# A change to a kernel

A Trainium2 kernel in raw Bass. Each change is traced through the code before it is run; then its result is given, and at the end why.

## The inputs

From the reference program:

~~~python
kernel_name = 'mk_adaln_d1_jaxref_r4_a360af'
_drawn_inputs = setup_inputs
def setup_inputs(seed: int=0):
    np.random.seed(seed)
    _w = jnp.asarray
    def _L0_attn_setup():
        import jax, jax.numpy as jnp
        import numpy as np
        EPS = 1e-15
        HEAD_DIM = 32
        PAD_VAL = 1.0
        key = jax.random.key(seed)
        k1, k2, k3, k4 = jax.random.split(key, 4)
        B, N, C = (2, 1024, 512)
        s = 1.0 / np.sqrt(C).astype(np.float32)
        x = jax.random.normal(k1, (B, N, C), jnp.float32)
        w_qkv = jax.random.normal(k2, (3 * C, C), jnp.float32) * s
        w_proj = jax.random.normal(k3, (C, C), jnp.float32) * s
        b_proj = jax.random.normal(k4, (C,), jnp.float32) * 0.01
        return {'x': x, 'w_qkv': w_qkv, 'w_proj': w_proj, 'b_proj': b_proj}
    _L0_attn_in = _L0_attn_setup()
    def _L0_ffn_setup():
        import jax, jax.numpy as jnp
        import numpy as np
        E = 8
        K = 2
        DIM = 512
        INTER = 352
        N_SHARED = 2
        STD = 0.02
        key = jax.random.key(seed)
        ks = jax.random.split(key, 9)
        B, S = (2, 512)
        return {'x': jax.random.normal(ks[0], (B, S, DIM), dtype=jnp.float32), 'gate_w': jax.random.normal(ks[1], (E, DIM), dtype=jnp.float32) * STD, 'router_bias': jnp.zeros((E,), dtype=jnp.float32), 'W1': jax.random.normal(ks[2], (E, DIM, INTER), dtype=jnp.float32) * STD, 'W3': jax.random.normal(ks[3], (E, DIM, INTER), dtype=jnp.float32) * STD, 'W2': jax.random.normal(ks[4], (E, INTER, DIM), dtype=jnp.float32) * STD, 'sw1': jax.random.normal(ks[5], (N_SHARED * INTER, DIM), dtype=jnp.float32) * STD, 'sw3': jax.random.normal(ks[6], (N_SHARED * INTER, DIM), dtype=jnp.float32) * STD, 'sw2': jax.random.normal(ks[7], (DIM, N_SHARED * INTER), dtype=jnp.float32) * STD}
    _L0_ffn_in = _L0_ffn_setup()
    _L0_c = _w((lambda *s: np.random.randn(*s).astype(np.float32) * 0.05)(4, 512))
    _L0_wmod = _w((lambda *s: np.random.randn(*s).astype(np.float32) * 0.05)(512, 6 * 512) * 512 ** (-0.5))
    _d = {'L0_attn_x': _L0_attn_in['x'], 'L0_attn_w_qkv': _L0_attn_in['w_qkv'], 'L0_attn_w_proj': _L0_attn_in['w_proj'], 'L0_attn_b_proj': _L0_attn_in['b_proj'], 'L0_ffn_gate_w': _L0_ffn_in['gate_w'], 'L0_ffn_router_bias': _L0_ffn_in['router_bias'], 'L0_ffn_W1': _L0_ffn_in['W1'], 'L0_ffn_W3': _L0_ffn_in['W3'], 'L0_ffn_W2': _L0_ffn_in['W2'], 'L0_ffn_sw1': _L0_ffn_in['sw1'], 'L0_ffn_sw3': _L0_ffn_in['sw3'], 'L0_ffn_sw2': _L0_ffn_in['sw2'], 'L0_c': _L0_c, 'L0_wmod': _L0_wmod}
    _x0 = _d['L0_attn_x']
    _d['L0_attn_x'] = jax.random.normal(jax.random.fold_in(jax.random.key(seed), 1), (4, 1024, 512), dtype=_x0.dtype)
    del _x0
    return _d
def setup_inputs(seed=0):
    import zlib
    import numpy as np
    out = dict(_drawn_inputs(seed))
    spreads = {'L0_ffn_router_bias': (0.0, 0.8)}
    factors = {'L0_attn_w_qkv': 5.444,
     'L0_attn_w_proj': 5.11,
     'L0_attn_b_proj': 8.0,
     'L0_ffn_gate_w': 8.0,
     'L0_ffn_W1': 7.974,
     'L0_ffn_W3': 7.808,
     'L0_ffn_W2': 7.806,
     'L0_ffn_sw1': 4.003,
     'L0_ffn_sw3': 3.918,
     'L0_ffn_sw2': 3.91,
     'L0_c': 2.848,
     'L0_wmod': 2.84}
    for name, (base, spread) in spreads.items():
        noise = np.random.default_rng([zlib.crc32(name.encode()), seed]).standard_normal(out[name].shape)
        drawn = base * np.exp(spread * noise) if base else spread * noise
        out[name] = jnp.asarray(drawn.astype(out[name].dtype))
    for name, factor in factors.items():
        out[name] = (out[name] * factor).astype(out[name].dtype)
    return out
~~~

## The kernel

This version passes the check below. Parts that the changes do not touch are left out, as marked.

~~~python
from contextlib import ExitStack
import concourse.bass as bass
from concourse import mybir
F32 = mybir.dt.float32
F16 = mybir.dt.float16
I32 = mybir.dt.int32
U32 = mybir.dt.uint32
ALU = mybir.AluOpType
ACT = mybir.ActivationFunctionType
AX = mybir.AxisListType
P = 128
B, N, C = 4, 1024, 512
HEAD = 32
T = B * N
TILES = T // P
BT = N // P
KC = C // P
E, TOP = 8, 2
INTER = 352
# ... lines 20 to 27 left out
VKW = P + 4
# ... lines 29 to 31 left out
GAB, SB, CB = range(3)
UP_COLS = KC * 2 * SHARED
SH_COLS = UP_COLS + SH_TILES * C
PIECE = SH_COLS // TILES
LAG = BT + 1
TAIL = LAG + 3
STEPS_PER_SLOT = 2
TAIL_STEPS = STEPS_PER_SLOT * TAIL
CHUNKS = TILES // 2
EARLY_STEPS = SH_TILES * CHUNKS
X_RING, QT_RING, HT_RING, XR_RING, X2_RING, H2T_RING, STAGE_RING, W_RING = 4, 10, 3, 2, 3, 3, 6, 4
G_RING, GB_RING, Y_RING = 4, 3, 3
# ... lines 44 to 48 left out
SPLITS_LAST = {-2: (5,), -1: (7, 8, 9)}
PAIR_RING = 4
TURNS_FROM = TAIL_STEPS + 11
# ... lines 52 to 64 stand in the diff
    if count > 0:
        eng.wait_ge(sem, count)
def ring_use(i, ring):
    return 16 * (i // ring + 1)
def ring_uses(total, j, ring):
    return 16 * len(range(j, total, ring))
# ... lines 71 to 75 left out
def rows_of(dram, i):
    return dram[i * P:(i + 1) * P, :]
# ... lines 78 to 89 left out
def w_turn(q):
    if q < TAIL_STEPS:
        return range(q // 2, q // 2 + 1) if q % 2 else range(0)
# ... lines 93 to 98 stand in the diff
    return q >= SH_TILES and q % SH_TILES == 1
def list_turn(q):
    return range(q - TURNS_FROM, q - TURNS_FROM + 1) if tile(q - TURNS_FROM) else range(0)
def step_width(j):
    return P if j < SH_TILES - 1 else SH_HALF
def sync_program(nc, m, sp):
# ... lines 105 to 143 left out
    def load_rows_f(b):
        at_least(sp, m.h_done, 8 * b - 8)
        for r, src in ((SA, m.mod_d[b, 0:C]), (CA, m.mod_d[b, C:2 * C])):
            sp.dma_start(m.rows_f[:, b % 2, r, :], src.partition_broadcast(P)).then_inc(m.rows_f_loaded[b % 2], 16)
# ... lines 148 to 155 stand in the diff
        at_least(sp, m.wp_lo, p - 1)
        sp.dma_start(m.wp_raw[:, p % 2, :], m.wproj_t[k * P:(k + 1) * P, :]).then_inc(m.wp_loaded[p % 2], 16)
# ... lines 158 to 165 left out
    def shared_step(q):
# ... lines 167 to 169 left out
        if j == 2 and n == 1:
            sp.wait_ge(m.s_gb_loaded, 48)
            sp.dma_start(m.out[T:T + P, :], m.s_gb[:, 0, :]).then_inc(m.spare_stored, 16)
        if j == 4 and n in (BT // 2 + 1, BT + 1):
# ... lines 174 to 180 stand in the diff
        sp.dma_start(m.wmod[:, k, 0:2 * C], m.wmod_d[k * P:(k + 1) * P, 0:2 * C]).then_inc(m.wmod_loaded[k], 16)
    for n in range(KC):
        sp.dma_start(m.stage[:, n, :], m.pieces[n][0]).then_inc(m.stage_loaded[n], 16)
    load_x(1)
    load_x(2)
    for s in range(-3, TILES + TAIL):
        t = s - LAG
# ... lines 188 to 193 stand in the diff
        store_x2(t - 2)
# ... lines 195 to 222 stand in the diff
        turn_h2(t - 2)
        if s == TILES:
# ... lines 225 to 231 stand in the diff
                shared_step(STEPS_PER_SLOT * (s - TILES) + r)
    for q in range(TAIL_STEPS, EARLY_STEPS):
        shared_step(q)
    def turn_g(t):
        if t < SLOT_TILES:
            if t == 2:
                sp.wait_ge(m.up_done, EARLY_STEPS - SH_TILES)
            sp.wait_ge(m.gathered[t % G_RING], ring_use(t, G_RING))
            at_least(sp, m.h3_done, t - G_RING + 1)
            sp.dma_start_transpose(m.xt[t % G_RING][:, :, :], m.g[t % G_RING][:, :]).then_inc(m.xt_loaded[t % G_RING], 16)
# ... lines 242 to 245 left out
def gpsimd_program(nc, m, pool):
# ... lines 247 to 256 left out
    def shift(i):
        if tile(i):
            pool.wait_ge(m.scaled, i + 1)
            at_least(pool, m.h_lo, i - 1)
            pool.tensor_tensor(m.h[:, i % 2, :], m.cen[:, i % 2, :], m.rows_f[:, (i // BT) % 2, SA, :], ALU.add).then_inc(m.h_done, 1)
# ... lines 262 to 265 left out
    def shift2(t):
        if tile(t):
            pool.wait_ge(m.scaled2, t + 1)
            at_least(pool, m.h2_lo, t - 1)
            pool.tensor_tensor(m.h2[:, t % 2, :], m.cen2[:, t % 2, :], m.rows_b[:, (t // BT) % 2, SB, :], ALU.add).then_inc(m.h2_done, 1)
    def add_bias(t):
        if tile(t):
            if t % BT == 0:
                pool.wait_ge(m.rows_b_loaded[(t // BT) % 2], 64 * (t // BT // 2 + 1))
            pool.wait_ge(m.xr_loaded[t % XR_RING], ring_use(t, XR_RING))
            at_least(pool, m.x2_done, t - 1)
            pool.tensor_tensor(m.xg[:, t % 2, :], m.xr[:, t % XR_RING, :], m.rows_b[:, (t // BT) % 2, GAB, :], ALU.add).then_inc(m.xg_done, 1)
# ... lines 278 to 281 left out
    def wp_scale(b, k):
        p = KC * b + k
        if k == 0:
            pool.wait_ge(m.rows_b_loaded[b % 2], 64 * (b // 2 + 1))
        pool.wait_ge(m.wp_loaded[p % 2], ring_use(p, 2))
        pool.tensor_tensor(m.wp_raw[:, p % 2, :], m.wp_raw[:, p % 2, :], m.rows_ga[:, :], ALU.mult).then_inc(m.wp_mul, 1)
    def add_shared(n):
        for u in range(2):
# ... lines 290 to 292 left out
            pool.indirect_dma_start(m.out, bass.IndirectOffsetOnAxis(ap=m.row_no[:, t:t + 1], axis=0), m.s_sum[:, u, :], None,
                                    compute_op=ALU.add).then_inc(m.shared_added[u], 16)
# ... lines 295 to 297 left out
    for s in range(-3, TILES + TAIL):
        t = s - LAG
        if s == 0:
            step(pool.memset(m.ident[:, :], 0.0))
            step(pool.affine_select(out=m.ident[:, :], in_=m.ident[:, :], compare_op=ALU.not_equal, fill=1.0,
# ... lines 303 to 305 left out
        if s == 2:
            step(pool.memset(m.heads[:, :], VK_SCALE))
            step(pool.affine_select(out=m.heads[:, :], in_=m.heads[:, :], compare_op=ALU.is_ge, fill=0.0,
                                    base=0, pattern=[[-HEAD, 4]], channel_multiplier=1))
            step(pool.affine_select(out=m.heads[:, :], in_=m.heads[:, :], compare_op=ALU.is_ge, fill=0.0,
                                    base=HEAD - 1, pattern=[[HEAD, 4]], channel_multiplier=-1))
            step(pool.tensor_copy(m.head_mask[:, :].rearrange("p (h e) -> p h e", h=4),
                                  m.heads[:, :].unsqueeze(2).to_broadcast([P, 4, HEAD])))
        shift(s + 2)
# ... lines 315 to 327 stand in the diff
            for q in range(STEPS_PER_SLOT * (s - TILES), STEPS_PER_SLOT * (s - TILES + 1)):
                if add_due(q):
# ... lines 330 to 344 left out
    pool.tensor_copy(m.values[:, :, :, 0], m.token_no[:, :].unsqueeze(1).to_broadcast([P, TOP, TILES])).then_inc(m.r_consts, 1)
    pool.iota(m.spare_row[:, :], [[1, 1]], base=T, channel_multiplier=1, allow_small_or_imprecise_dtypes=True).then_inc(m.r_consts, 1)
    def gather(t):
        if t < SLOT_TILES:
            r = t % G_RING
            at_least(pool, m.xt_loaded[r], 16 * (t // G_RING))
            pool.indirect_dma_start(m.g[r][:, :], None, m.h2_d,
                                    bass.IndirectOffsetOnAxis(ap=m.slot_token[:, t:t + 1], axis=0)).then_inc(m.gathered[r], 16)
# ... lines 353 to 358 left out
    def scatter(t):
        pool.wait_ge(m.ey_ready, t + 1)
        at_least(pool, m.scattered, 16 * t)
        pool.indirect_dma_start(m.out, bass.IndirectOffsetOnAxis(ap=m.slot_row[:, t:t + 1], axis=0), m.y[:, t % Y_RING, :], None,
                                compute_op=ALU.add).then_inc(m.scattered, 16)
    for q in range(TAIL_STEPS, EARLY_STEPS):
# ... lines 365 to 368 left out
    gather(0)
    gather(1)
    pool.wait_ge(m.s_t1_done, 3 * BT)
    gather_gate(0)
    pool.wait_ge(m.at_lo, EARLY_STEPS)
    gather(2)
# ... lines 375 to 387 stand in the diff
    def stats(i):
        if tile(i):
# ... lines 390 to 395 left out
            v.tensor_scalar(m.rstd[:, i % 4, :], m.mv[:, i % 4, 1:2], LN_EPS, None, ALU.add).then_inc(m.stat, 1)
    def centre(i):
        if tile(i):
# ... lines 399 to 402 left out
            v.scalar_tensor_tensor(out=m.cen[:, i % 2, :], in0=m.xb[:, i % X_RING, :], scalar=m.mv[:, i % 4, 0:1],
                                   in1=m.rows_f[:, (i // BT) % 2, CA, :], op0=ALU.subtract, op1=ALU.mult).then_inc(m.cen_done, 1)
# ... lines 405 to 423 left out
    def key_value_sums(b):
# ... lines 425 to 428 left out
        for j in range(2):
            v.tensor_tensor(m.vk_tmp[:, 2 * j:2 * j + 2, 0:P], m.ps_vk[j][:, :, 0:P],
                            m.head_mask[:, :].unsqueeze(1).to_broadcast([P, 2, P]), ALU.mult).then_inc(m.vk_part, 1)
            v.tensor_tensor(m.vk_tmp[:, 2 * j:2 * j + 2, P:VKW], m.heads[:, :].unsqueeze(1).to_broadcast([P, 2, 4]),
                            m.ps_vk[j][:, :, P:P + 1].to_broadcast([P, 2, 4]), ALU.mult).then_inc(m.vk_part, 1)
# ... lines 434 to 436 left out
    def sh_low(i):
        if tile(i):
            v.wait_ge(m.s_hi, i + 1)
            cols = slice(i * PIECE, (i + 1) * PIECE)
            v.scalar_tensor_tensor(out=m.sh[:, 1, cols], in0=m.sstage[:, i % 2, :], scalar=SCALE, in1=m.sh[:, 0, cols],
                                   op0=ALU.mult, op1=ALU.subtract).then_inc(m.s_lo, 1)
    def divide(t):
        if tile(t):
            v.wait_ge(m.o_done, t + 1)
            v.tensor_scalar(m.den[:, :, :, :], m.ps_o[:, :, 0:2 * VKW].rearrange("p b (g n) -> p b g n", g=2)[:, :, :, P:VKW],
                            DEN_EPS, None, ALU.add).then_inc(m.div, 1)
# ... lines 448 to 473 left out
    def centre2(t):
        if tile(t):
            if t % BT == 0:
                v.wait_ge(m.rows_b_loaded[(t // BT) % 2], 64 * (t // BT // 2 + 1))
            v.wait_ge(m.stat2, 3 * t + 2)
            at_least(v, m.h2_done, t - 1)
            v.scalar_tensor_tensor(out=m.cen2[:, t % 2, :], in0=m.x2[:, t % X2_RING, :], scalar=m.mv2[:, t % 2, 0:1],
                                   in1=m.rows_b[:, (t // BT) % 2, CB, :], op0=ALU.subtract, op1=ALU.mult).then_inc(m.cen2_done, 1)
# ... lines 482 to 485 left out
    def wp_low(b, k):
        p = KC * b + k
        v.wait_ge(m.wp_hi, p + 1)
        v.scalar_tensor_tensor(out=m.wproj[:, b % 2, k, 1, :], in0=m.wp_raw[:, p % 2, :], scalar=SCALE, in1=m.wproj[:, b % 2, k, 0, :],
                               op0=ALU.mult, op1=ALU.subtract).then_inc(m.wp_lo, 1)
    def split_low(n):
        dst = m.pieces[n][1]
        v.wait_ge(m.stage_hi, n + 1)
        v.scalar_tensor_tensor(out=dst[:, 1, :], in0=m.stage[:, n % STAGE_RING, :], scalar=SCALE, in1=dst[:, 0, :],
                               op0=ALU.mult, op1=ALU.subtract).then_inc(m.stage_lo, 1)
    def multiply(q):
        n, j = q // SH_TILES, q % SH_TILES
        v.wait_ge(m.silu, q + 1)
        if j < SH_TILES - 1:
            v.scalar_tensor_tensor(out=m.s_act[:, q % 2, :], in0=m.ps_h[j % 3][:, 1, :], scalar=1.0 / SCALE,
                                   in1=m.s_act[:, q % 2, :], op0=ALU.mult, op1=ALU.mult).then_inc(m.act_done, 1)
        else:
            v.wait_ge(m.h3c_done, n + 1)
            v.tensor_tensor(m.s_act[0:SH_HALF, q % 2, :], m.s_h3c[0:SH_HALF, :], m.s_act[0:SH_HALF, q % 2, :], ALU.mult).then_inc(m.act_done, 1)
# ... lines 505 to 513 left out
    def add(n):
        for u in range(2):
            i, t = 2 * n + u, 2 * n + u
            v.wait_ge(m.sy_done, i + 1)
            if n == 0:
                v.wait_ge(m.s_gb_loaded, 48)
            if n in (BT, BT + BT // 2):
                v.wait_ge(m.s_gb_loaded, 64 if n == BT else 80)
            at_least(v, m.shared_added[u], 16 * n)
            v.scalar_tensor_tensor(out=m.s_sum[:, u, :], in0=m.ps_sy[u][:, 0:C], scalar=1.0 / SCALE, in1=m.s_gb[:, (t // BT) % 2, :],
                                   op0=ALU.mult, op1=ALU.mult).then_inc(m.s_t1_done, 1)
    def w_low(p):
        _, dst, rows, cols = w_piece(m, p)
        v.wait_ge(m.w_hi, p + 1)
        v.scalar_tensor_tensor(out=dst[:, 1, :], in0=m.w_stage[0:rows, p % W_RING, 0:cols], scalar=SCALE, in1=dst[:, 0, :],
                               op0=ALU.mult, op1=ALU.subtract).then_inc(m.w_lo, 1)
    mod_steps = 0
    def mod_step(instruction):
        nonlocal mod_steps
# ... lines 533 to 550 stand in the diff
            v.wait_ge(m.silu_done, 1)
            for k in range(KC):
                v.tensor_copy(m.sct_rep[:, k, :], m.sct[:, k, 0:1].to_broadcast([P, P])).then_inc(m.rep_done, 1)
        if s == -2:
            v.wait_ge(m.bc_done, 2)
            v.tensor_scalar(m.rows_f[:, 0, CA, :], m.ps_o[:, 1, :], 1.0, None, ALU.add).then_inc(m.row0_done, 1)
            v.wait_ge(m.row0_done, 2)
# ... lines 558 to 568 left out
        if s == 1:
            v.wait_ge(m.stage_hi, len(m.pieces) + 1)
            v.scalar_tensor_tensor(out=m.gate[:, :, E:2 * E], in0=m.gstage[:, :, :], scalar=SCALE, in1=m.gate[:, :, 0:E],
                                   op0=ALU.mult, op1=ALU.subtract).then_inc(m.stage_lo, 1)
# ... lines 573 to 585 left out
        if s == 0:
            v.wait_ge(m.mod_done, 2)
            v.tensor_scalar(m.mod[:, C:2 * C], m.ps_o[0:B, 0, :], 1.0, None, ALU.add).then_inc(m.mod_copied, 1)
        if s < TILES:
            divide(t)
        if s >= TILES:
            multiply(q + 1)
            low(q)
            if add_due(q + 1):
                add((q + 1) // SH_TILES - 1)
        residual(t - 1)
        stats2(t - 1)
        if 0 < s <= TILES and s % BT == 0:
# ... lines 599 to 612 stand in the diff
    steps = 0
    def step(instruction):
        nonlocal steps
# ... lines 616 to 618 left out
    def sum_logits():
        v.wait_ge(m.l_ready, TILES)
        v.tensor_tensor(m.logits[:, :, 0:E], m.logits[:, :, 0:E], m.logits[:, :, E:2 * E], ALU.add).then_inc(m.logits_ready, 1)
    def bias_scores():
        v.wait_ge(m.scores_ready, 1)
        v.wait_ge(m.r_consts, PICKED)
        step(v.tensor_tensor(m.sel[:, :, :], m.scores[:, :, :], m.bias[:, :].unsqueeze(1).to_broadcast([P, TILES, E]), ALU.add))
# ... lines 626 to 637 left out
    def pick_second():
        pick(1)
        v.tensor_tensor(m.both[:, :, :], m.choice[:, 0, :, :], m.choice[:, 1, :, :], ALU.add).then_inc(m.both_ready, 1)
# ... lines 641 to 654 left out
    run = m.run
# ... lines 656 to 751 left out
def scalar_program(nc, m, act):
# ... lines 753 to 804 left out
    def wp_high(b, k):
        p = KC * b + k
        act.wait_ge(m.wp_mul, p + 1)
        if k == 0:
            at_least(act, m.y_done, 8 * b - 8)
        act.activation(m.wproj[:, b % 2, k, 0, :], m.wp_raw[:, p % 2, :], ACT.Copy, scale=SCALE).then_inc(m.wp_hi, 1)
# ... lines 811 to 838 left out
    def w_load(p):
        if p < E * WP:
            at_least(act, m.w_lo, p - W_RING + 1)
            src, _, rows, cols = w_piece(m, p)
            act.dma_start(m.w_stage[0:rows, p % W_RING, 0:cols], src).then_inc(m.w_loaded[p % W_RING], 16)
# ... lines 844 to 849 left out
    def w_high(p):
        _, dst, rows, cols = w_piece(m, p)
# ... lines 852 to 858 left out
        act.activation(dst[:, 0, :], staged, ACT.Copy, scale=SCALE).then_inc(m.w_hi, 1)
# ... lines 860 to 863 left out
    act.wait_ge(m.c_loaded, 16)
    act.activation(m.sct[:, :, :], m.ct[:, :, :], ACT.Silu).then_inc(m.silu_done, 1)
    act.wait_ge(m.wmod_loaded[KC - 1], 16)
# ... lines 867 to 870 left out
    for s in range(-3, TILES + TAIL):
        t = s - LAG
        if s == -2:
            act.wait_ge(m.bc_done, 1)
            act.activation(m.rows_f[:, 0, SA, :], m.ps_o[:, 0, :], ACT.Copy).then_inc(m.row0_done, 1)
# ... lines 876 to 884 left out
        if s == 1:
            act.wait_ge(m.c_loaded, 48)
            act.activation(m.gate[:, :, 0:E], m.gstage[:, :, :], ACT.Copy, scale=SCALE).then_inc(m.stage_hi, 1)
# ... lines 888 to 891 left out
        for n in SPLITS_LAST.get(s, ()):
# ... lines 893 to 895 left out
        if s == -2:
            load_stage(STAGE_RING + 2)
            load_stage(STAGE_RING + 3)
        v_high(s)
# ... lines 900 to 926 stand in the diff
        if s >= TILES:
            q = STEPS_PER_SLOT * (s - TILES)
# ... lines 929 to 957 left out
    def e_high(t):
        act.wait_ge(m.at_done, t + 1)
        at_least(act, m.ey_done, t - 1)
        act.activation(m.at[:, t % 2, 0, :, :], m.ps_a[:, :, :], ACT.Copy).then_inc(m.e_at_hi, 1)
# ... lines 962 to 966 left out
def tensor_program(nc, m, pe):
    def project_k(i):
        if tile(i):
# ... lines 970 to 973 left out
            for k in range(KC):
                mm = split_matmul(nc, m.ps_k[:, :], (m.ht[:, i % HT_RING, k, :], m.ht[:, i % HT_RING, KC + k, :]),
                                  (m.wqkv[:, k, 0, C:2 * C], m.wqkv[:, k, 1, C:2 * C]), k == 0, k == KC - 1)
            mm.then_inc(m.k_done, 1)
    def project_v(i):
        if tile(i):
# ... lines 980 to 982 left out
            for k in range(KC):
                mm = split_matmul(nc, m.ps_v[:, :], (m.ht[:, i % HT_RING, k, :], m.ht[:, i % HT_RING, KC + k, :]),
                                  (m.wqkv[:, k, 0, 2 * C:3 * C], m.wqkv[:, k, 1, 2 * C:3 * C]), k == 0, k == KC - 1)
            mm.then_inc(m.v_done, 1)
    def project_q(i):
        if tile(i):
# ... lines 989 to 991 left out
            for g in range(GRP):
                for k in range(KC):
                    mm = split_matmul(nc, m.ps_q[:, g, :], (m.wqkv[:, k, 0, g * P:(g + 1) * P], m.wqkv[:, k, 1, g * P:(g + 1) * P]),
                                      (m.ht[:, i % HT_RING, k, :], m.ht[:, i % HT_RING, KC + k, :]), k == 0, k == KC - 1)
            mm.then_inc(m.q_done, 1)
    def sum_keys_values(i):
        if tile(i):
# ... lines 999 to 1005 left out
            for g in range(GRP):
                cols = slice(g * P, (g + 1) * P)
# ... lines 1008 to 1012 left out
                mm = nc.tensor.matmul(out, kl, vh, start=False, stop=c == BT - 1, skip_group_check=True)
            mm.then_inc(m.vk_done, 1)
    def attend(t):
        if tile(t):
# ... lines 1017 to 1021 left out
            for g in range(GRP):
                mm = split_matmul(nc, m.ps_o[:, g // 2, (g % 2) * VKW:(g % 2 + 1) * VKW], (m.qt[:, t % QT_RING, 0, g, :], m.qt[:, t % QT_RING, 1, g, :]),
                                  (m.vk[:, b % 2, 0, g, :], m.vk[:, b % 2, 1, g, :]), True, True)
            mm.then_inc(m.o_done, 1)
    def project_out(t):
        if tile(t):
# ... lines 1028 to 1031 left out
            for k in range(KC):
                mm = split_matmul(nc, m.ps_y[:, :], (m.ot[:, t % 2, k, :], m.ot[:, t % 2, KC + k, :]),
                                  (m.wproj[:, b % 2, k, 0, :], m.wproj[:, b % 2, k, 1, :]), k == 0, k == KC - 1)
            mm.then_inc(m.y_done, 1)
    def logits(t):
        if tile(t):
# ... lines 1038 to 1040 left out
            for k in range(KC):
                nc.tensor.matmul(m.ps_l[:, :], m.h2t[:, t % H2T_RING, k, :], m.gate[:, k, :], start=k == 0, stop=False, skip_group_check=True)
                mm = nc.tensor.matmul(m.ps_l[:, 0:E], m.h2t[:, t % H2T_RING, KC + k, :], m.gate[:, k, 0:E], start=False, stop=k == KC - 1, skip_group_check=True)
# ... lines 1044 to 1066 stand in the diff
            pe.wait_ge(m.s_ht_loaded[n % 2], 2 * ring_use(n, 2))
        at_least(pe, m.act_done, q - 2)
        if q == 2:
            pe.wait_ge(m.q_lo, TILES)
        for part in range(2 if j < SH_TILES - 1 else 1):
            for k in range(KC):
                lo = k * 2 * SHARED + (2 * j + part) * P
                mm = split_matmul(nc, m.ps_h[j % 3][:, part, :].rearrange("p (t n) -> p t n", t=2),
                                  (m.sh[:, 0, lo:lo + P], m.sh[:, 1, lo:lo + P]),
                                  (m.s_ht[:, n % 2, :, k, :], m.s_ht[:, n % 2, :, KC + k, :]), k == 0, k == KC - 1)
        mm.then_inc(m.up_done, 1)
# ... lines 1078 to 1096 left out
    for k in range(KC):
        pe.wait_ge(m.wmod_loaded[k], 16)
        for r in (0, 1):
            mm = nc.tensor.matmul(m.ps_o[:, r, :], m.sct_rep[:, k, :], m.wmod[:, k, r * C:(r + 1) * C], start=k == 0, stop=k == KC - 1)
            if k == KC - 1:
                mm.then_inc(m.bc_done, 1)
    modulate(0)
    pe.wait_ge(m.row0_done, 2)
    modulate(1)
    for s in range(TILES + TAIL):
# ... lines 1107 to 1114 left out
            down(q // SH_TILES - 1)
        project_q(s)
# ... lines 1117 to 1126 stand in the diff
                down((q + 1) // SH_TILES - 1)
            project_out(t - 1)
# ... lines 1129 to 1135 stand in the diff
                nc.tensor.matmul(m.ps_r[:, part, :], lhs[:, :], m.both[:, :, :].rearrange("p t e -> p (t e)"),
# ... lines 1137 to 1143 stand in the diff
                                 m.tile_is[:, t % PAIR_RING, k, :, :].rearrange("p t n -> p (t n)"),
                                 start=t == 0 and k == 0, stop=t == TILES - 1 and k == TOP - 1, skip_group_check=True).then_inc(m.pair_used, 1)
    def expert_of(t):
        return pe.value_load(m.eid[0:1, t:t + 1], min_val=0, max_val=E - 1)
    def e_up(t):
        expert = expert_of(t)
        pe.wait_ge(m.xt_loaded[t % G_RING], ring_use(t, G_RING))
        for which, ps, done in ((0, m.ps_h1, m.h1_done), (1, m.ps_h3, m.h3_done)):
            at_least(pe, m.e_act, t)
            cols = slice(which * INTER, (which + 1) * INTER)
            for k in range(KC):
                mm = split_matmul(nc, ps[:, 0:INTER], (m.xt[t % G_RING][:, k, :], m.xt[t % G_RING][:, KC + k, :]),
                                  (m.w13[:, bass.ds(expert, 1), k, 0, cols].rearrange("p o n -> p (o n)"),
                                   m.w13[:, bass.ds(expert, 1), k, 1, cols].rearrange("p o n -> p (o n)")), k == 0, k == KC - 1)
            mm.then_inc(done, 1)
    def e_turn(t):
        pe.wait_ge(m.e_act, t + 1)
        at_least(pe, m.e_at_lo, t)
        for k in range(IT):
            mm = nc.tensor.transpose(m.ps_a[:, k, :], m.a[:, t % 2, k * P:(k + 1) * P], m.ident[:, :])
        mm.then_inc(m.at_done, 1)
    def e_down(t):
# ... lines 1166 to 1168 left out
        for k in range(IT):
            w = min(P, INTER - k * P)
            mm = split_matmul(nc, m.ps_ey[:, 0:C], (m.at[0:w, t % 2, 0, k, :], m.at[0:w, t % 2, 1, k, :]),
                              (m.w2[0:w, bass.ds(expert, 1), k, 0, :].rearrange("p o n -> p (o n)"),
                               m.w2[0:w, bass.ds(expert, 1), k, 1, :].rearrange("p o n -> p (o n)")), k == 0, k == IT - 1)
        mm.then_inc(m.ey_done, 1)
# ... lines 1175 to 1188 left out
def place_buffers(nc, m):
    def region(start, end):
        at = start
        def sb(name, shape, dt):
            nonlocal at
            size = 4
            for n in shape[1:]:
                size = size * n
            size = size if dt != F16 else size // 2
            t = nc.alloc_sbuf_tensor_at(name, shape, dt, offset=at)
            at += (size + 31) // 32 * 32
            assert at <= end, (name, at, end)
            return t
# ... lines 1202 to 1211 left out
    sb = region(FIRST, KEPT)
    m.ident = sb("ident", [P, P], F32)
# ... lines 1214 to 1227 left out
    m.sct = sb("sct", [P, KC, B], F32)
# ... lines 1229 to 1236 left out
    sb = region(SHARED_AT, BACK_AT)
# ... lines 1238 to 1247 left out
    sb = region(BACK_AT, END)
# ... lines 1249 to 1254 left out
    m.rows_ga = sb("rows_ga", [P, C], F32)
# ... lines 1256 to 1263 left out
    m.ol = sb("ol", [P, 2, 2, C], F16)
    m.ot = sb("ot", [P, 2, 2 * KC, P], F16)
# ... lines 1266 to 1277 stand in the diff
    m.s_ht = sb("s_ht", [P, 2, 2, 2 * KC, P], F16)
    m.s_gb = sb("s_gb", [P, 2, C], F32)
# ... lines 1280 to 1283 left out
    sb = region(W_STAGE_AT, W_AT)
    m.w_stage = sb("w_stage", [P, W_RING, C], F32)
    sb = region(W_AT, W_END)
# ... lines 1287 to 1289 left out
    sb = region(NAMES_AT, W_END)
# ... lines 1291 to 1294 left out
    m.before = sb("before", [P, P], F16)
# ... lines 1296 to 1298 left out
    m.run = sb("run", [P, E, TILES], F32)
# ... lines 1300 to 1321 left out
    sb = region(NAMES_AT, W_END)
# ... lines 1323 to 1326 left out
    sb = region(NAMES_AT + 2 * TILES * E * 4, W_END)
# ... lines 1328 to 1331 left out
    m.g = [(first, first, second, second)[j](f"g{j}", [P, 2 * C], F16) for j in range(G_RING)]
    m.xt = [(first, first, third, third)[j](f"xt{j}", [P, 2 * KC, P], F16) for j in range(G_RING)]
    m.gbr = [region(at, at + 2048)(f"gbr{j}", [P, C], F32) for j, at in enumerate((GATE_AT, ACT_AT, T1_AT))]
    m.y = region(AT_AT, AT_AT + 6144)("y", [P, Y_RING, C], F32)
    sb = region(W_END, END)
    m.a = sb("a", [P, 2, IT * P], F32)
    m.at = sb("at", [P, 2, 2, IT, P], F16)
def name_semaphores(m, sem):
    def ring(name, n):
# ... lines 1341 to 1347 stand in the diff
    m.x_loaded, m.s_loaded, m.ht_loaded = ring("x_loaded", X_RING), ring("s_loaded", 2), ring("ht_loaded", HT_RING)
    m.rows_f_loaded, m.rows_b_loaded, m.wp_loaded = ring("rows_f_loaded", 2), ring("rows_b_loaded", 2), ring("wp_loaded", 2)
# ... lines 1350 to 1355 left out
    m.xr_loaded, m.ot_loaded, m.h2t_loaded = ring("xr_loaded", XR_RING), ring("ot_loaded", 2), ring("h2t_loaded", H2T_RING)
    m.x2_stored, m.hl2_stored, m.h2t_stored = ring("x2_stored", X2_RING), ring("hl2_stored", 2), ring("h2t_stored", H2T_RING)
# ... lines 1358 to 1362 left out
    m.s_gb_loaded, m.up_done, m.silu, m.h3c_done = sem("s_gb_loaded"), sem("up_done"), sem("silu"), sem("h3c_done")
# ... lines 1364 to 1368 left out
    m.w_loaded, m.w_hi, m.w_lo = ring("w_loaded", W_RING), sem("w_hi"), sem("w_lo")
    m.gathered, m.xt_loaded, m.gbr_loaded = ring("gathered", G_RING), ring("xt_loaded", G_RING), ring("gbr_loaded", GB_RING)
# ... lines 1371 to 1374 left out
def adaln_block(nc, x, wqkv_t, wproj_t, b_proj, gate_t, router_bias, w1_d, w3_d, w2_d, sh_flat, c_t, wmod_d, out):
    m = Parts()
    m.x, m.wqkv_t, m.wproj_t, m.b_proj, m.gate_t, m.router_bias = x, wqkv_t, wproj_t, b_proj, gate_t, router_bias
    m.w1_d, m.w3_d, m.w2_d, m.sh_flat, m.c_t, m.wmod_d, m.out = w1_d, w3_d, w2_d, sh_flat, c_t, wmod_d, out
# ... lines 1379 to 1385 stand in the diff
        def ps(name, shape):
            return ctx.enter_context(nc.psum_tensor(name, shape, F32))
        bank_k, bank_v, bank_q = ps("ps_kh", [P, C]), ps("ps_vh", [P, C]), ps("ps_qh", [P, C])
        bank_s = [ps(f"ps_vs{j}", [P, C]) for j in range(2)]
        bank_o, bank_y = ps("ps_o", [P, 2, C]), ps("ps_y", [P, C])
        m.ps_k, m.ps_v, m.ps_q = bank_k, bank_v, bank_q[:, :].rearrange("p (g n) -> p g n", g=GRP)
# ... lines 1392 to 1400 stand in the diff
        m.ps_list = bank_o[:, 1, 0:LISTED * SLOT_TILES].rearrange("p (t n) -> p t n", n=LISTED)
        m.ps_h1, m.ps_h3 = bank_o[:, 0, :], bank_o[:, 1, :]
        m.ps_a = bank_y[:, 0:IT * P].rearrange("p (k n) -> p k n", k=IT)
# ... lines 1404 to 1421 left out
def kernel(L0_attn_x, L0_attn_w_qkv, L0_attn_w_proj, L0_attn_b_proj, L0_ffn_gate_w, L0_ffn_router_bias, L0_ffn_W1,
           L0_ffn_W3, L0_ffn_W2, L0_ffn_sw1, L0_ffn_sw3, L0_ffn_sw2, L0_c, L0_wmod):
    import numpy as np
    import concourse.bacc as bacc
    from concourse.bass_utils import run_bass_kernel_spmd as run
    def t(a):
        return np.ascontiguousarray(np.asarray(a).T)
    sw1, sw3, sw2 = t(L0_ffn_sw1), t(L0_ffn_sw3), t(L0_ffn_sw2)
    turns = [w[:, j * P:(j + 1) * P] for j in range(SH_TILES) for w in (sw1, sw3)]
    up = np.concatenate(turns, axis=1).reshape(KC, P, 2 * SHARED).transpose(1, 0, 2).reshape(P, -1)
    down = np.zeros((SH_TILES * P, C), sw2.dtype)
    down[:SHARED] = sw2
    down[SHARED:] = sw2[5 * P:]
# ... lines 1435 to 1441 stand in the diff
        "wmod_d": np.ascontiguousarray(L0_wmod),
    }
# ... lines 1444 to 1448 left out
    return r.results[0]["out_0"][0:T].reshape(B, N, C)
~~~

## The check

Each version is built for the chip and then run in the instruction-level simulator with its race detector on. The run must end, and the outputs must be finite and agree with the reference within bounds. A version can fail by a data race, a semaphore race, a deadlock, NaN or inf, wrong values, a read of memory that it has not written, or a refusal by the build. The simulator fills memory that was never written with NaN and refuses most reads of bytes that still belong to an earlier tile. The race detector takes semaphore waits and drains, with what follows from them, as order. Queue order serves between TensorE's matmuls and transposes, except in the row-tile case below; on another engine it does not order a compute instruction's write after an earlier compute instruction's read, whatever the distance. It also counts as data races, when nothing orders them, two engines on one PSUM bank and 32-partition quadrant, reads included; two matmuls from different row tiles of one tiling mode into one bank and quadrant; and two Pool instructions in which different Q7 cores both read or both write the same 16 partitions, the cores being counted from each operand's start partition. A wait on an engine's compute instruction covers its earlier compute instructions. Most reads of SBUF or PSUM bytes last written under another tensor's name are refused, padding included.

## Change 1, to the kernel above

~~~diff
--- before.py
+++ after.py
@@ -52,13 +52,12 @@
 LISTED = 3
 PICKED = 4
 BIG = 1e30
-LIST_STEP = TURNS_FROM + TILES + 1
+LIST_STEP = TURNS_FROM + TILES + 2
 LAST_PIECES = 6
 SHARED_PIECES = (E - 1) * WP
 TAIL_PIECES = TAIL
 VK_OPS = 6
-GA, GB, SHIFT, GAIN, GAB_ROW = range(5)
-MOD_ROWS = 5
+MODS = 6
 class Parts:
     pass
 def at_least(eng, sem, count):
@@ -93,6 +92,11 @@
     if q < EARLY_STEPS - LAST_PIECES:
         return spread(TAIL_PIECES, E * WP, q - TAIL_STEPS, EARLY_STEPS - LAST_PIECES - TAIL_STEPS)
     return range(0)
+def wp_turn(s):
+    b, k = (s - 5) // BT, (s - 5) % BT
+    if BT < s <= TILES and k < KC:
+        return ((b, k),) if b else ()
+    return ((0, 0),) if s == 7 else ((0, 1),) if s == 8 else ((0, 2), (0, 3)) if s == 9 else ()
 def down_due(q):
     return q >= SH_TILES and q % SH_TILES == 0
 def add_due(q):
@@ -148,8 +152,8 @@
     def load_rows_b(b):
         at_least(sp, m.h2_done, 8 * b - 8)
         at_least(sp, m.wp_mul, KC * b)
-        sp.dma_start(m.rows_ga[:, :], m.mod2_d[GA, b, :].partition_broadcast(P)).then_inc(m.rows_b_loaded[b % 2], 16)
-        for r, src in ((GAB, m.mod2_d[GAB_ROW, b, :]), (SB, m.mod2_d[SHIFT, b, :]), (CB, m.mod2_d[GAIN, b, :])):
+        sp.dma_start(m.rows_ga[:, :], m.mod_d[b, 2 * C:3 * C].partition_broadcast(P)).then_inc(m.rows_b_loaded[b % 2], 16)
+        for r, src in ((GAB, m.gab_d[b, :]), (SB, m.mod_d[b, 3 * C:4 * C]), (CB, m.mod_d[b, 4 * C:5 * C])):
             sp.dma_start(m.rows_b[:, b % 2, r, :], src.partition_broadcast(P)).then_inc(m.rows_b_loaded[b % 2], 16)
     def load_wp(b, k):
         p = KC * b + k
@@ -174,7 +178,7 @@
             b = n // (BT // 2) + 1
             sp.wait_ge(m.s_t1_done, BT * (b - 1))
             sp.wait_ge(m.spare_stored, 16)
-            sp.dma_start(m.s_gb[:, b % 2, :], m.mod2_d[GB, b, :].partition_broadcast(P)).then_inc(m.s_gb_loaded, 16)
+            sp.dma_start(m.s_gb[:, b % 2, :], m.mod_d[b, 5 * C:6 * C].partition_broadcast(P)).then_inc(m.s_gb_loaded, 16)
     sp.dma_start(m.ct[:, :, :], m.c_t.rearrange("(k p) b -> p k b", p=P)).then_inc(m.c_loaded, 16)
     load_x(0)
     for k in range(KC):
@@ -188,6 +192,9 @@
         if s >= -1:
             load_x(s + 4)
         load_sh(s)
+        for b, k in wp_turn(s + 1):
+            if s > 6:
+                load_wp(b, k)
         if s == TILES - 1:
             sp.wait_ge(m.ht_loaded[(TILES - 1) % HT_RING], ring_use(TILES - 1, HT_RING))
             load_h(0)
@@ -195,28 +202,24 @@
         store_h2t(t - 3)
         if s == 1:
             sp.wait_ge(m.mod_copied, 2)
-            sp.dma_start(m.mod_d[:, :], m.mod[:, :]).then_inc(m.mod_stored, 16)
+            sp.dma_start(m.mod_d[:, 0:2 * C], m.mod[:, 0:2 * C]).then_inc(m.mod_stored, 16)
             sp.wait_ge(m.mod_stored, 16)
         if s == 6:
-            sp.wait_ge(m.mod_copied, 3)
-            sp.dma_start(m.mod2_d.rearrange("j b (k n) -> (j b k) n", k=KC), m.modr[:, :]).then_inc(m.mod_stored, 16)
-            sp.dma_start(m.gb_d.rearrange("b (k n) -> (b k) n", k=KC), m.modr[GB * B * KC:(GB + 1) * B * KC, :]).then_inc(m.mod_stored, 16)
-            sp.wait_ge(m.mod_stored, 48)
+            sp.wait_ge(m.mod_step, 12)
+            sp.dma_start(m.mod_d[:, 2 * C:6 * C], m.mod[:, 2 * C:6 * C]).then_inc(m.mod_stored, 16)
+            sp.dma_start(m.gab_d, m.gate_tmp[:, 0:C]).then_inc(m.mod_stored, 16)
+            sp.dma_start(m.gb_d, m.mod[:, 5 * C:6 * C]).then_inc(m.mod_stored, 16)
+            sp.wait_ge(m.mod_stored, 64)
             sp.wait_ge(m.stage_lo, len(m.pieces) + 1)
             load_rows_b(0)
             load_xr(0)
+            for k in (0, 1):
+                load_wp(0, k)
         turn_h(s + 2)
         if s < TILES and s % BT == 2 and s // BT + 1 < B:
             load_rows_f(s // BT + 1)
         if BT < s < TILES and s % BT == 4:
             load_rows_b(s // BT)
-        if 7 <= s <= 8:
-            for k in (0, 1) if s == 7 else (2, 3):
-                load_wp(0, k)
-        if BT < s < TILES + BT and s % BT in (5, 6, 7) and s < TILES:
-            load_wp(s // BT, s % BT - 5)
-        if BT < s < TILES + BT and s % BT == 0:
-            load_wp(s // BT - 1, 3) if s // BT - 1 >= 1 else None
         if s >= LAG:
             load_xr(t + 1)
         turn_o(t)
@@ -225,7 +228,7 @@
             sp.wait_ge(m.cen_done, TILES)
             sp.wait_ge(m.h_done, TILES)
             for b in range(2):
-                sp.dma_start(m.s_gb[:, b, :], m.mod2_d[GB, b, :].partition_broadcast(P)).then_inc(m.s_gb_loaded, 16)
+                sp.dma_start(m.s_gb[:, b, :], m.mod_d[b, 5 * C:6 * C].partition_broadcast(P)).then_inc(m.s_gb_loaded, 16)
             sp.dma_start(m.bias[:, :], m.router_bias.partition_broadcast(P)).then_inc(m.s_gb_loaded, 16)
         if s >= TILES:
             for r in range(STEPS_PER_SLOT):
@@ -315,13 +318,8 @@
         shift2(t - 2)
         deviation(s + 3)
         add_bias(t)
-        if 7 <= s <= 8:
-            for k in (0, 1) if s == 7 else (2, 3):
-                wp_scale(0, k)
-        if BT < s < TILES and s % BT in (5, 6, 7):
-            wp_scale(s // BT, s % BT - 5)
-        if BT < s <= TILES and s % BT == 0 and s // BT - 1 >= 1:
-            wp_scale(s // BT - 1, 3)
+        for b, k in wp_turn(s):
+            wp_scale(b, k)
         o_low(t)
         deviation2(t - 1)
         if s >= TILES:
@@ -375,13 +373,14 @@
     gather(3)
     gather_gate(1)
     gather_gate(2)
+    gather(4)
     add_shared(CHUNKS - 1)
     pool.wait_ge(m.spare_stored, 16)
     for j in range(2):
         pool.wait_ge(m.shared_added[j], 16 * CHUNKS)
     for t in range(SLOT_TILES):
         scatter(t)
-        gather(t + G_RING)
+        gather(t + G_RING + 1)
         gather_gate(t + GB_RING)
     pool.wait_ge(m.scattered, 16 * SLOT_TILES)
 def vector_program(nc, m, v):
@@ -533,18 +532,13 @@
         mod_steps += 1
         instruction.then_inc(m.mod_step, 1)
         v.wait_ge(m.mod_step, mod_steps)
-    def finish_modulation():
-        v.wait_ge(m.mod_done, 3)
-        v.wait_ge(m.c_loaded, 48)
-        gates, sgn, mag = m.ps_modt[:, GA:GB + 1, :, :], m.sgn2[:, :, :, :], m.mag2[:, :, :, :]
-        mod_step(v.tensor_scalar(sgn, gates, 0.0, 2.0, ALU.is_ge, ALU.mult))
+    def clamp(j):
+        mag, sgn, g = m.gate_tmp[:, 0:C], m.gate_tmp[:, C:2 * C], m.mod[:, j * C:(j + 1) * C]
+        mod_step(v.tensor_scalar(sgn, g, 0.0, 2.0, ALU.is_ge, ALU.mult))
         mod_step(v.tensor_scalar(sgn, sgn, -1.0, None, ALU.add))
-        mod_step(v.tensor_tensor(mag, gates, sgn, ALU.mult))
+        mod_step(v.tensor_tensor(mag, g, sgn, ALU.mult))
         mod_step(v.tensor_scalar(mag, mag, 0.25, None, ALU.max))
-        mod_step(v.tensor_tensor(m.modt[:, GA:GB + 1, :, :], mag, sgn, ALU.mult))
-        mod_step(v.tensor_tensor(m.modt[:, GAB_ROW, :, :], m.modt[:, GA, :, :], m.bproj[:, :].unsqueeze(1).to_broadcast([P, B, KC]), ALU.mult))
-        mod_step(v.tensor_copy(m.modt[:, SHIFT, :, :], m.ps_modt[:, SHIFT, :, :]))
-        mod_step(v.tensor_scalar(m.modt[:, GAIN, :, :], m.ps_modt[:, GAIN, :, :], 1.0, None, ALU.add))
+        mod_step(v.tensor_tensor(g, mag, sgn, ALU.mult))
     for s in range(-3, TILES + TAIL):
         t = s - LAG
         if s == -3:
@@ -599,14 +593,21 @@
             vk_low(s // BT - 1)
         sh_low(s)
         if s == 4:
-            finish_modulation()
-        if 7 <= s <= 8:
-            for k in (0, 1) if s == 7 else (2, 3):
-                wp_low(0, k)
-        if BT < s < TILES and s % BT in (5, 6, 7):
-            wp_low(s // BT, s % BT - 5)
-        if BT < s <= TILES and s % BT == 0 and s // BT - 1 >= 1:
-            wp_low(s // BT - 1, 3)
+            v.wait_ge(m.mod_copied, 3)
+            clamp(2)
+            v.wait_ge(m.c_loaded, 48)
+            mod_step(v.tensor_tensor(m.gate_tmp[:, 0:C], m.mod[:, 2 * C:3 * C], m.bproj[:, :], ALU.mult))
+        if s == 5:
+            v.wait_ge(m.mod_copied, MODS)
+            mod_step(v.tensor_scalar(m.mod[:, 4 * C:5 * C], m.mod[:, 4 * C:5 * C], 1.0, None, ALU.add))
+            sgn, mag, g = m.gate_tmp[:, C:2 * C], m.mag2[:, :], m.mod[:, 5 * C:6 * C]
+            mod_step(v.tensor_scalar(sgn, g, 0.0, 2.0, ALU.is_ge, ALU.mult))
+            mod_step(v.tensor_scalar(sgn, sgn, -1.0, None, ALU.add))
+            mod_step(v.tensor_tensor(mag, g, sgn, ALU.mult))
+            mod_step(v.tensor_scalar(mag, mag, 0.25, None, ALU.max))
+            mod_step(v.tensor_tensor(g, mag, sgn, ALU.mult))
+        for b, k in wp_turn(s):
+            wp_low(b, k)
         if s >= TILES:
             for p in (*w_turn(q), *w_turn(q + 1)):
                 w_low(p)
@@ -900,27 +901,22 @@
         if 0 < s <= TILES and s % BT == 0:
             vk_high(s // BT - 1)
         if s == 0:
-            act.dma_start(m.bproj[:, :], m.b_proj).then_inc(m.c_loaded, 16)
+            act.dma_start(m.bproj[:, :], m.b_proj.partition_broadcast(B)).then_inc(m.c_loaded, 16)
             act.dma_start(m.gstage[:, :, :], m.gate_t.rearrange("(k p) e -> p k e", p=P)).then_inc(m.c_loaded, 16)
             act.wait_ge(m.mod_done, 1)
             act.activation(m.mod[:, 0:C], m.ps_y[0:B, :], ACT.Copy).then_inc(m.mod_copied, 1)
         if 0 <= s <= 1:
             for k in range(KC):
                 cols = slice((2 + 2 * s) * C, (4 + 2 * s) * C)
-                act.dma_start(m.wmod[:, k, cols], m.wmod_d[k * P:(k + 1) * P, cols]).then_inc(m.wmod_loaded[k], 16)
+                act.dma_start(m.wmod[:, k, cols], m.wmod_d[k * P:(k + 1) * P, cols]).then_inc(m.wmod_loaded[KC * (s + 1) + k], 16)
         if s < TILES:
             o_high(t)
         sh_high(s)
-        if s == 5:
-            act.wait_ge(m.mod_done, 4)
-            act.activation(m.modr[:, :], m.ps_modr[:, :], ACT.Copy).then_inc(m.mod_copied, 1)
-        if 7 <= s <= 8:
-            for k in (0, 1) if s == 7 else (2, 3):
-                wp_high(0, k)
-        if BT < s < TILES and s % BT in (5, 6, 7):
-            wp_high(s // BT, s % BT - 5)
-        if BT < s <= TILES and s % BT == 0 and s // BT - 1 >= 1:
-            wp_high(s // BT - 1, 3)
+        for j in m.mod_slots.get(s, ()):
+            act.wait_ge(m.mod_done, j + 1)
+            act.activation(m.mod[:, j * C:(j + 1) * C], m.ps_mod[j], ACT.Copy).then_inc(m.mod_copied, 1)
+        for b, k in wp_turn(s):
+            wp_high(b, k)
         if s == TILES:
             for p in range(W_RING - 1):
                 w_load(p)
@@ -1044,23 +1040,9 @@
             mm.then_inc(m.l_done, 1)
     def modulate(j):
         for k in range(KC):
-            pe.wait_ge(m.wmod_loaded[k], 16)
+            pe.wait_ge(m.wmod_loaded[KC * (j // 2) + k], 16)
             mm = nc.tensor.matmul(m.ps_mod[j], m.sct[:, k, :], m.wmod[:, k, j * C:(j + 1) * C], start=k == 0, stop=k == KC - 1)
         mm.then_inc(m.mod_done, 1)
-    def modulate_turned():
-        pe.wait_ge(m.row0_done, 2)
-        pe.wait_ge(m.mod_copied, 2)
-        for k in range(KC):
-            pe.wait_ge(m.wmod_loaded[k], 48)
-        for row, j in ((GA, 2), (GB, 5), (SHIFT, 3), (GAIN, 4)):
-            for c in range(KC):
-                for k in range(KC):
-                    at = j * C + c * P
-                    mm = nc.tensor.matmul(m.ps_modt[:, row, :, c], m.wmod[:, k, at:at + P], m.sct[:, k, :], start=k == 0, stop=k == KC - 1)
-        mm.then_inc(m.mod_done, 1)
-    def turn_modulation():
-        pe.wait_ge(m.mod_step, 8)
-        nc.tensor.transpose(m.ps_modr[:, :], m.modt[:, :, :, :].rearrange("p j b k -> p (j b k)"), m.ident[:, :]).then_inc(m.mod_done, 1)
     def up(q):
         n, j = q // SH_TILES, q % SH_TILES
         if j == 0:
@@ -1117,10 +1099,14 @@
         if s < TILES:
             project_out(t - 1)
         sum_keys_values(s)
-        if s == 3:
-            modulate_turned()
-        if s == 4:
-            turn_modulation()
+        for j in m.mod_slots.get(s, ()):
+            if j == 2:
+                pe.wait_ge(m.row0_done, 2)
+            if j == 3:
+                pe.wait_ge(m.mod_copied, 2)
+            if j >= 4:
+                pe.wait_ge(m.mod_copied, j - 1)
+            modulate(j)
         if s >= TILES:
             up(q + 1)
             if down_due(q + 1):
@@ -1129,7 +1115,7 @@
         logits(t - 3)
     for q in range(TAIL_STEPS, EARLY_STEPS):
         up(q)
-        if q == TAIL_STEPS + 5:
+        if q == TAIL_STEPS + 6:
             pe.wait_ge(m.both_ready, 1)
             pe.wait_ge(m.r_consts, 5)
             for part, lhs in ((0, m.before), (1, m.ones)):
@@ -1137,7 +1123,7 @@
                                  start=True, stop=True).then_inc(m.ranks_done, 1)
         if down_due(q):
             down(q // SH_TILES - 1)
-        for t in list_turn(q - 1):
+        for t in list_turn(q - 2):
             for k in range(TOP):
                 pe.wait_ge(m.pair_ready, (1 + TOP) * t + 2 + k)
                 nc.tensor.matmul(m.ps_list.rearrange("p t n -> p (t n)"), m.lane_is[:, t % PAIR_RING, k, :],
@@ -1266,12 +1252,10 @@
     sb = region(BACK_AT + QT_RING * 2 * GRP * P * 2 + 2 * 2 * GRP * VKW * 2 + 2 * PIECE * 4, END)
     m.wmod = sb("wmod", [P, KC, 6 * C], F32)
     m.stage = sb("stage", [P, STAGE_RING, C], F32)
-    m.mod = sb("mod", [B, 2 * C], F32)
-    m.modt = sb("modt", [P, MOD_ROWS, B, KC], F32)
-    m.modr = sb("modr", [MOD_ROWS * B * KC, P], F32)
-    m.sgn2 = sb("sgn2", [P, 2, B, KC], F32)
-    m.mag2 = sb("mag2", [P, 2, B, KC], F32)
-    m.bproj = sb("bproj", [P, KC], F32)
+    m.mod = sb("mod", [B, 6 * C], F32)
+    m.gate_tmp = sb("gate_tmp", [B, 2 * C], F32)
+    m.mag2 = sb("mag2", [B, C], F32)
+    m.bproj = sb("bproj", [B, C], F32)
     m.gstage = sb("gstage", [P, KC, E], F32)
     m.sct_rep = region(BACK_AT + (QT_RING - 1) * 2 * GRP * P * 2, END)("sct_rep", [P, KC, P], F32)
     sb = region(SHARED_AT, W_STAGE_AT)
@@ -1341,7 +1325,7 @@
         return [sem(f"{name}{j}") for j in range(n)]
     m.c_loaded, m.silu_done, m.rep_done, m.bc_done = sem("c_loaded"), sem("silu_done"), sem("rep_done"), sem("bc_done")
     m.row0_done = sem("row0_done")
-    m.wmod_loaded, m.stage_loaded = ring("wmod_loaded", KC), ring("stage_loaded", STAGE_RING)
+    m.wmod_loaded, m.stage_loaded = ring("wmod_loaded", 3 * KC), ring("stage_loaded", STAGE_RING)
     m.stage_hi, m.stage_lo = sem("stage_hi"), sem("stage_lo")
     m.mod_done, m.mod_copied, m.mod_step, m.mod_stored = sem("mod_done"), sem("mod_copied"), sem("mod_step"), sem("mod_stored")
     m.consts = sem("consts")
@@ -1379,7 +1363,7 @@
     def dram(name, shape, dt):
         return nc.dram_tensor(name, shape, dt).ap()
     m.h2_d, m.h2t_d = dram("h2_d", (T, 2 * C), F16), dram("h2t_d", (TILES, P, 2 * C), F16)
-    m.mod_d, m.mod2_d, m.gb_d = dram("mod_d", (B, 2 * C), F32), dram("mod2_d", (MOD_ROWS, B, C), F32), dram("gb_d", (B, C), F32)
+    m.mod_d, m.gab_d, m.gb_d = dram("mod_d", (B, 6 * C), F32), dram("gab_d", (B, C), F32), dram("gb_d", (B, C), F32)
     with ExitStack() as ctx:
         name_semaphores(m, lambda name: ctx.enter_context(nc.semaphore(name)))
         place_buffers(nc, m)
@@ -1392,9 +1376,8 @@
         m.ps_vk = [bank_s[j][:, 0:2 * (P + 1)].rearrange("p (g n) -> p g n", g=2) for j in range(2)]
         m.ps_o, m.ps_y = bank_o, bank_y
         m.ps_l = bank_o[:, 1, 2 * VKW:2 * VKW + 2 * E]
-        m.ps_mod = [bank_y[0:B, :], bank_o[0:B, 0, :]]
-        m.ps_modt = bank_o[:, 0, 0:4 * B * KC].rearrange("p (j b k) -> p j b k", j=4, b=B)
-        m.ps_modr = bank_o[0:MOD_ROWS * B * KC, 1, 0:P]
+        m.ps_mod = [bank_y[0:B, :], bank_o[0:B, 0, :], bank_o[0:B, 1, :], bank_y[0:B, :], bank_o[0:B, 0, :], bank_o[0:B, 1, :]]
+        m.mod_slots = {3: (2, 3), 4: (4, 5)}
         m.ps_h = [b[:, :].rearrange("p (s n) -> p s n", s=2) for b in (bank_k, bank_v, bank_q)]
         m.ps_sy = bank_s
         m.ps_r = bank_o[:, 0, :].rearrange("p (s n) -> p s n", s=2)
@@ -1435,7 +1418,7 @@
     down = down.reshape(SH_TILES, P, C).transpose(1, 0, 2).reshape(P, -1)
     arrays = {
         "x": np.ascontiguousarray(L0_attn_x).reshape(T, C), "wqkv_t": t(L0_attn_w_qkv), "wproj_t": t(L0_attn_w_proj),
-        "b_proj": t(np.asarray(L0_attn_b_proj).reshape(KC, P)), "gate_t": t(L0_ffn_gate_w),
+        "b_proj": np.ascontiguousarray(L0_attn_b_proj), "gate_t": t(L0_ffn_gate_w),
         "router_bias": np.ascontiguousarray(L0_ffn_router_bias), "w1_d": np.ascontiguousarray(L0_ffn_W1),
         "w3_d": np.ascontiguousarray(L0_ffn_W3), "w2_d": np.ascontiguousarray(L0_ffn_W2),
         "sh_flat": np.ascontiguousarray(np.concatenate([up, down], axis=1)), "c_t": t(L0_c),
~~~

### Trace

1. The diff, hunk by hunk.
- Constants: `LIST_STEP` moves up by one; `MODS = 6` replaces the modulation row names.
- New `wp_turn(s)`, yielding (b, k) pairs for the output projection weights.
- `load_rows_b`, `s_gb`: sources become column slices of `mod_d`, plus `gab_d`.
- SP loop: `load_wp` calls move to `wp_turn(s + 1)` under `s > 6`, plus k = 0, 1 at s = 6. The store at s = 6 waits `mod_step` 12 and `mod_stored` 64.
- Pool: `wp_scale` by `wp_turn(s)`; `gather(4)` is added and the loop uses `t + G_RING + 1`.
- Vector: `clamp`, new s = 4 and s = 5 modulation, `wp_low` by `wp_turn(s)`.
- Scalar: `bproj` broadcast, per-group `wmod_loaded`, copies by `mod_slots`, `wp_high`.
- PE: `modulate(2..5)` at s = 3, 4; ranks one step later; `list_turn(q - 2)`.
- Buffers: `mod`, `gate_tmp`, `mag2`, `bproj` on 4 partitions; 12 `wmod_loaded` semaphores; `ps_mod` has six entries.

2. List steps: SH_TILES = 6, TAIL = 12, TAIL_STEPS = 24, TURNS_FROM = 35, EARLY_STEPS = 96. The last PE list turn is t = 31 at q = 35 + 31 + 2 = 68, and LIST_STEP is 69. Before, it was 67 and 68. The lag of one step is kept. Does ranks at q = 30 block PE? `up(30)` waits `act_done` 28, which needs only `multiply(27)`. The Vector line waiting on `ranks_done` is left out, so its position stays unseen.

3. `mod_step` count: `clamp(2)` gives 5, the bias product 1, the gain 1, and the second clamp 5, so 12. SP's `sp.wait_ge(m.mod_step, 12)` matches. `mod_stored`: 16 at s = 1, then three DMAs, so 64. Column block 3 is written only by Scalar, and Vector's wait for `mod_copied` MODS before step 7 carries it to SP.

4. PSUM: j = 2 uses bank_o half 1 after `row0_done` 2. j = 3 uses bank_y after `mod_copied` 2. j = 4 waits 3 and j = 5 waits 4. Could `mod_copied` 2 be met by the j = 0 and j = 2 copies, without Vector's j = 1 increment? The j = 2 copy needs `mod_done` 3 from PE at s = 3, behind `project_k(3)` and `sum_keys_values(3)`. The waits inside those are left out, but their inputs come from Vector work issued after s = 0. No fault is shown there.

5. `wmod_loaded`: s = 0 loads columns 2C:4C on index 4 + k, s = 1 loads 4C:6C on 8 + k. `modulate` waits `KC * (j // 2) + k` at 16, which is 4 + k for j = 2, 3 and 8 + k for j = 4, 5. These agree.

6. Modulation operands: `mod`, `gate_tmp`, `mag2` and `bproj` all start at partition 0 and have shape [4, 512] in each instruction, so two-input Vector operations stay in one quadrant. `gate_tmp[:, 0:C]` holds the bias product from s = 4; step s = 5 uses `mag2` and the other half, leaving it whole until the store. `c_loaded` 48 is all three DMAs. Region growth is 20480 − 5200 = 15280 bytes; BACK_AT and END are left out, so the total cannot be formed.

7. `gather(4)` takes ring slot 0 and waits `xt_loaded[0]` at 16, which `turn_g(0)` gives. SP reaches `turn_g(0)` after its shared steps, and Pool has already waited `at_lo` EARLY_STEPS. In the loop, `gather(t + 5)` waits on the turn of tile t + 1, whose `h3_done` need is t − 2; `scatter(t)` before it already has `ey_ready` t + 1. No cycle appears.

8. `wp_turn` by hand, with BT = 8, KC = 4, TILES = 32:
- s = 7: not above BT, gives (0, 0).
- s = 8: gives (0, 1).
- s = 9: (9 − 5) % 8 = 4, so it falls through to (0, 2), (0, 3).
- s = 13 to 16: b = 1, k = 0 to 3. Likewise 21 to 24 and 29 to 32.
Consumers on Pool, Scalar and Vector all use `wp_turn(s)` and so take each p from 0 to 15 once, in order.

9. The SP side for the same values: at s = 6 the `s > 6` guard skips `wp_turn(7)`, and `for k in (0, 1): load_wp(0, k)` loads p = 0 and p = 1. At s = 7 the loop evaluates `wp_turn(8)` = (0, 1), and `s > 6` is true, so `load_wp(0, 1)` is issued again. At s = 8, `wp_turn(9)` gives (0, 2), (0, 3). Later trips, such as s = 12 with `wp_turn(13)` = (1, 0), load once. So p = 1 is loaded twice, in total 17 loads.

10. Does a wait separate the two loads of p = 1? In `load_wp`, `at_least(sp, m.wp_lo, p - 1)` with p = 1 asks for 0 and emits nothing. Both DMAs write `wp_raw[:, 1, :]` and increment `wp_loaded[1]`. Between them, SP runs the rest of s = 6 and the start of s = 7: h and x loads, none visibly waiting on `wp_loaded[1]`, whose consumer is Pool at s = 8. The Trainium skill's DMA page says two DMAs through the same queue are not ordered in their writes; only the completion semaphore orders them. The second write is therefore unordered with the first: a write-write race, certain in the issue order.

11. What follows on `wp_loaded[1]`: Pool's `wp_scale(0, 1)` waits 16, and with both DMAs in flight either one's increments may fill it. Pool then multiplies `wp_raw[:, 1, :]` in place while the second load may still write. Next, p = 3 waits `ring_use(3, 2)` = 32, which the duplicate already supplies, so Pool can read the slot before the load of p = 3 lands. The count stays 16 ahead for p = 5, 7 and so on. Semaphore misuse and wrong weights are thus later effects of the same duplicate.

12. Ranking: the first event is the second DMA into `wp_raw[:, 1, :]` at s = 7, before Pool's wait at s = 8. The two writes carry equal bytes, which does not make them ordered. The ambiguous wait on `wp_loaded[1]` is the next candidate label. The forecast is a data race on `wp_raw` slot 1.

Verdict before the run: it fails with a data race (chance of passing: 4 in 100).

### Result

The version failed with a data race.

~~~text
RaceCondition: Single-core race (core 0)
WRITE(wp_raw_86) without proper synchronization with prior op WRITE(wp_raw_86) that updates wp_loaded1 to 16, but this WRITE only waited on wp_loaded1 >= 0. Both are SDMA packets (numbered per (queue, engine) ring, over the whole run, in the order their producers registered them): prior is packets on HWDGE queue of SP (qSPDynamicHW) engines 0,1,2,3,4,5,6,7,8,9,10,11,12,13,14,15 (#47 on engine 0); current is packets on HWDGE queue of SP (qSPDynamicHW) engines 0,1,2,3,4,5,6,7,8,9,10,11,12,13,14,15 (#51 on engine 0): same ring (engine 0), but no packet from #47 up to (not including) #51 carries D [cut]
Prior Instruction I-247 :  SP DMACopy out=[dt.float32@wp_raw_86_set+512:[[1024, 128], [1, 512]]] in=[dt.float32@in_wproj_t_set+65536:[[512, 128], [1, 512]]] queue=qSPDynamicHW mode=Copy oob_is_err=True cce_op=AluOpType.bypass single_packet=False ant_dge_precooked=True  update:S[wp_loaded1]+=16
Current Instruction I-255 :  SP DMACopy out=[dt.float32@wp_raw_86_set+512:[[1024, 128], [1, 512]]] in=[dt.float32@in_wproj_t_set+65536:[[512, 128], [1, 512]]] queue=qSPDynamicHW mode=Copy oob_is_err=True cce_op=AluOpType.bypass single_packet=False ant_dge_precooked=True  update:S[wp_loaded1]+=16
~~~

## Trying a fix

Steps 9 and 10 found this: I-247 and I-255 both write `wp_raw` slot 1, and the current write waits only for `wp_loaded1` >= 0; the message is cut after "carries D". A repair must issue p = 1 once; raising the guard keeps the early pair at s = 6.

~~~diff
--- before.py
+++ after.py
@@ -194,5 +194,5 @@
         load_sh(s)
         for b, k in wp_turn(s + 1):
-            if s > 6:
+            if s > 7:
                 load_wp(b, k)
         if s == TILES - 1:
~~~

SP now loads p = 0 and 1 at s = 6, nothing at s = 7, and p = 2 and 3 at s = 8, so 16 loads match 16 uses and `wp_loaded[1]` counts true. The load of p = 3 waits for `wp_lo` 2, which Vector gives at s = 8, before SP reaches `turn_h(10)`. Left-out lines could turn that into a deadlock, or the new modulation could hide a second race; both seem less likely than a pass. Chance of passing: 80 in 100.

The patched version passed the check.

The run confirms the forecast for the guard: the patched version passed in the simulator and was not run on a chip. The patch cures the fault and takes back nothing of the change. With p = 3 now requested before `turn_h(10)`, SP waits there for `wp_lo` 2. The forecast's deadlock risk leaned on left-out lines, and no deadlock appeared. The printed lines show no other place to mend.

## Why change 1 failed

The deciding rule is in the Trainium skill's DMA page: one queue does not order two DMA writes; a wait for the first one's full completion count does. Before the change each p was loaded once, so `at_least(sp, m.wp_lo, p - 1)` covered every reuse of a `wp_raw` slot.

A chip can be harmed too, though both copies carry equal bytes (not run). The second copy can land after Pool's in-place multiply and overwrite the product.

The trace in hindsight. The trace's forecast was right, and steps 9 and 10 decided it.

One number is false. Step 6 says "20480 − 5200 = 15280". `place_buffers` pads each tensor to 32 bytes, so the old 16-byte `bproj` took 32; the removed tensors total 5216 and growth is 15264.

The surplus count in step 11 recounts correctly; the patched version does not have it.

Steps 2, 4 and 7 leaned partly on left-out lines. The failing run does not settle steps 2 and 7, but the patch leaves those lines alone and the patched version passes in the simulator.

To carry over. When a producer's schedule is rewritten as a shared function called one step ahead, with the first items issued by hand, list every (step, item) pair on the producer side across the hand-over and check that each item is issued once.
